# A change to a kernel

A Trainium2 kernel in raw Bass. Each change is traced through the code before it is run; then its result is given, and at the end why.

## The inputs

The reference program's inputs, by name, type and shape:

~~~text
x: float32 [32, 64, 128]
ctx_768: float32 [32, 1601, 96]
L0_xattn_Wq: float32 [128, 128]
L0_xattn_bq: float32 [128]
L0_xattn_Wk: float32 [96, 128]
L0_xattn_bk: float32 [128]
L0_xattn_Wv: float32 [96, 128]
L0_xattn_bv: float32 [128]
L0_xattn_Wo: float32 [128, 128]
L0_xattn_bo: float32 [128]
L0_attn_scale1: float32 [128]
L0_attn_scale2: float32 [128]
L0_attn_wq: float32 [128, 128]
L0_attn_wk: float32 [128, 128]
L0_attn_wv: float32 [128, 128]
L0_attn_wg1: float32 [16, 128]
L0_attn_bg1: float32 [16]
L0_attn_wg2: float32 [128, 16]
L0_attn_bg2: float32 [128]
L0_attn_wog: float32 [128, 128]
L0_attn_bog: float32 [128]
L0_attn_wo: float32 [128, 128]
L0_attn_w_gate: float32 [512, 128]
L0_attn_w_up: float32 [512, 128]
L0_attn_w_down: float32 [128, 512]
L0_ffn_slot_init: float32 [64, 128]
L0_ffn_w1: float32 [256, 64]
L0_ffn_b1: float32 [64]
L0_ffn_w2: float32 [64, 64]
L0_ffn_b2: float32 [64]
L0_ffn_tau: float32 [1]
L0_ffn_Wih: float32 [384, 128]
L0_ffn_Whh: float32 [384, 128]
L0_ffn_bih: float32 [384]
L0_ffn_bhh: float32 [384]
L0_ffn_wq: float32 [128, 32]
L0_ffn_bq: float32 [32]
L0_ffn_wk: float32 [128, 32]
L0_ffn_bk: float32 [32]
L0_ffn_wv: float32 [128, 128]
L0_ffn_bv: float32 [128]
L0_ffn_ln_g: float32 [128]
L0_ffn_ln_b: float32 [128]
L0_ffn_wvp: float32 [128, 128]
L0_ffn_bvp: float32 [128]
L0_ffn_wo: float32 [128, 128]
L0_ffn_bo: float32 [128]
~~~

## The kernel

This version passes the check below. Parts that the changes do not touch are left out, as marked.

~~~python
from contextlib import ExitStack
import numpy as np
import concourse.bass as bass
from concourse import mybir
F32 = mybir.dt.float32
I32 = mybir.dt.int32
ALU = mybir.AluOpType
ACT = mybir.ActivationFunctionType
AX = mybir.AxisListType
P = 128
B, NQ, C = 32, 64, 128
NKV, CKV = 1601, 96
H, D = 16, 8
TOK = B * NQ
CH = 512
NC = TOK // CH
NB = -(-NKV // P)
PAIRS = H // 2
SCALE = D ** -0.5
CLAMP = 10000.0
HID = 4 * C
SLOTS = 64
TOPK = 8
DQ = C // 4
NT = TOK // P
PB = CH // NQ
KCH = [(c * CH, min(CH, NKV - c * CH)) for c in range(-(-NKV // CH))]
KBL = [(i * P, min(P, NKV - i * P)) for i in range(NB)]
UNITS = len(KCH) + 4 + 1
SUM_LOW, SUM_HIGH = 1e-10, 1e30
def pack():
    first = [("x_wq", C, C), ("x_wk", CKV, C), ("x_wv", CKV, C), ("mean", P, P), ("head_mask", P, H),
             ("bias_a", P, 4), ("sel_num", P, 4 * P), ("sel_den", P, 4 * P), ("ident", P, P), ("ones", P, P),
             ("x_wo", C, C)]
    second = [("g_wq", C, C), ("g_wk", C, C), ("g_wv", C, D * C), ("g_wg1", C, 16), ("g_wg2", 16, C),
              ("g_wog", C, C), ("g_wo", C, C), ("w_gate", C, HID), ("w_up", C, HID), ("w_down", C, 4 * C),
              ("head_sum", P, D * P), ("head_mean", P, P), ("bias_b", P, 21), ("w1x", C, 64),
              ("w1s", C, 64), ("w2", 64, SLOTS), ("b2", P, SLOTS), ("wih", C, 3 * C), ("whh", C, 3 * C),
              ("s_wq", C, DQ), ("s_wk", C, DQ), ("s_wv", C, C), ("s_wvp", C, C), ("s_wo", C, C),
              ("slots", C, SLOTS)]
    where, widths = {}, []
    for a, group in enumerate((first, second)):
        col = 0
        for name, rows, cols in group:
            where[name] = (a, col, rows, cols)
            col += cols
        widths.append(col)
    return where, widths
WHERE, WIDTHS = pack()
BIAS_A = ["x_bq", "x_bk", "x_bv", "x_bo"]
BIAS_B = ["scale1", "scale2", "bg1", "bg2", "bog", "b1", "bih_r", "bih_z", "bih_n", "bhh_r", "bhh_z",
          "bhh_n", "s_bq", "s_bk", "s_bv", "ln_g", "ln_b", "s_bvp", "s_bo", "tau", "zero"]
def perceiver(nc, x_t, ctx_t, w_a, w_b, out_t, force_general=False):
    with ExitStack() as stack:
        def sb(name, shape, dt=F32):
            return stack.enter_context(nc.sbuf_tensor(name, shape, dt))
        def sem(name):
            return stack.enter_context(nc.semaphore(name))
        WA = sb("WA", [P, WIDTHS[0]])
        WB = sb("WB", [P, WIDTHS[1]])
        X = sb("X", [P, TOK])
        AT = sb("AT", [P, TOK])
        QT = sb("QT", [P, TOK])
        arena = sb("arena", [P, 13 * TOK])
        small = sb("small", [P, 1024])
        flag = sb("flag", [1, 2], I32)
        PS = stack.enter_context(nc.psum_tensor("PS", [P, 8, CH], F32))
        def w(name):
            a, col, rows, cols = WHERE[name]
            return (WA, WB)[a][0:rows, col:col + cols]
        def bias(name, rows=P):
            group, array, names = (("bias_a", WA, BIAS_A) if name in BIAS_A else ("bias_b", WB, BIAS_B))
            col = WHERE[group][1] + names.index(name)
            return array[0:rows, col:col + 1]
        def slot(k, n=1):
            return arena[:, k * TOK:(k + n) * TOK]
        def chunk(buf, c):
            return buf[:, c * CH:(c + 1) * CH]
        used = [0]
        def carve(cols):
            used[0] += cols
            assert used[0] <= 13 * TOK
            return arena[:, used[0] - cols:used[0]]
        ctx_sb = [carve(NKV)[0:CKV, :] for _ in range(2)]
        k_sb = [carve(NKV) for _ in range(2)]
        v_sb = [carve(NB * PAIRS * 32).rearrange("p (n h m) -> p n h m", n=NB, h=PAIRS) for _ in range(2)]
        q_bd = [carve(H * NQ) for _ in range(2)]
        p_sb = [carve(H * NQ) for _ in range(2)]
        o_sb = [carve(2 * P) for _ in range(2)]
        s_sb = carve(NKV)
        pt_sb = carve(NB * P).rearrange("p (n q) -> p n q", n=NB)
        okay = small[:, 0:64]
        okay_a = small[:, 64:128]
        okay_b = small[:, 128:192]
        recip = small[:, 192:256]
        okay_min = small[:, 256:257]
        row_neg = small[:, 258:259]
        ctx_mean = small[0:CKV, 260:292]
        v_mean = small[:, 292:324]
        real = small[:, 324:388]
        real_all = small[:, 388:452]
        real_min = small[:, 452:453]
        class Signals(dict):
            def __missing__(self, name):
                self[name] = sem(name)
                return self[name]
        s = Signals()
        ctx_in = [sem("ctx_in0"), sem("ctx_in1")]
        PE, V, A, G = nc.tensor, nc.vector, nc.scalar, nc.gpsimd
        eps = sb("eps", [P, 1])
        ps = PS
        NORMS = {
            "norm1": (X, AT, slot(11), slot(12), "mean"),
            "norm2": (X, slot(0), slot(1), slot(2), "mean"),
            "normo": (slot(6), slot(6), slot(7), slot(11), "head_mean"),
            "norm3": (X, slot(0), slot(1), slot(2), "mean"),
            "norms": (slot(9), slot(9), slot(10), slot(11), "mean"),
        }
        ORDER = list(NORMS)
        def base(tag):
            return NC * ORDER.index(tag)
        def norm_ready(tag, c):
            return s["norm_ready"], base(tag) + c + 1
        def norm_pe(pe, tag, src_ready):
            src, dst, centred, square, weight = NORMS[tag]
            for c in range(NC):
                src_ready(c)
                PE.matmul(ps[:, c, :], w(weight), chunk(src, c), start=True, stop=True).then_inc(s["norm_mean"], 1)
            for c in range(NC):
                pe.wait_ge(s["norm_squared"], base(tag) + c + 1)
                PE.matmul(ps[:, c, :], w(weight), chunk(square, c), start=True, stop=True).then_inc(s["norm_var"], 1)
        def norm_act(act, tag):
            src, dst, centred, square, weight = NORMS[tag]
            for c in range(NC):
                act.wait_ge(s["norm_centred"], base(tag) + c + 1)
                A.activation(chunk(square, c), chunk(centred, c), ACT.Square).then_inc(s["norm_squared"], 1)
            for c in range(NC):
                act.wait_ge(s["norm_var"], base(tag) + c + 1)
                A.activation(chunk(square, c), ps[:, c, :], ACT.Sqrt, bias=eps[:, 0:1]).then_inc(s["norm_root"], 1)
        def norm_dve(dve, tag):
            src, dst, centred, square, weight = NORMS[tag]
            for c in range(NC):
                dve.wait_ge(s["norm_mean"], base(tag) + c + 1)
                V.tensor_tensor(chunk(centred, c), chunk(src, c), ps[:, c, :], ALU.subtract)\
                    .then_inc(s["norm_centred"], 1)
            for c in range(NC):
                dve.wait_ge(s["norm_root"], base(tag) + c + 1)
                V.reciprocal(chunk(square, c), chunk(square, c)).then_inc(s["norm_inverse"], 1)
                dve.wait_ge(s["norm_inverse"], base(tag) + c + 1)
                V.tensor_tensor(chunk(dst, c), chunk(centred, c), chunk(square, c), ALU.mult)\
                    .then_inc(s["norm_ready"], 1)
        RMS = {
# ... lines 153 to 155 left out
        def rms_base(tag):
            return NC * list(RMS).index(tag)
        def rms_pe(pe, tag):
            square = RMS[tag][2]
            for c in range(NC):
                pe.wait_ge(s["rms_squared"], rms_base(tag) + c + 1)
                PE.matmul(ps[:, 4 + c, :], w("mean"), chunk(square, c), start=True, stop=True)\
                    .then_inc(s["rms_mean"], 1)
        def rms_act(act, tag, src_ready):
            src, dst, square, scale = RMS[tag]
            for c in range(NC):
                act.wait_ge(*src_ready(c))
                A.activation(chunk(square, c), chunk(src, c), ACT.Square).then_inc(s["rms_squared"], 1)
            for c in range(NC):
                act.wait_ge(s["rms_mean"], rms_base(tag) + c + 1)
                A.activation(chunk(square, c), ps[:, 4 + c, :], ACT.Sqrt).then_inc(s["rms_root"], 1)
        def rms_dve(dve, tag):
            src, dst, square, scale = RMS[tag]
            for c in range(NC):
                dve.wait_ge(s["rms_root"], rms_base(tag) + c + 1)
                V.tensor_scalar(chunk(square, c), chunk(square, c), 1e-6, None, ALU.add).then_inc(s["rms_step"], 1)
                dve.wait_ge(s["rms_step"], 2 * (rms_base(tag) + c) + 1)
                V.reciprocal(chunk(square, c), chunk(square, c)).then_inc(s["rms_step"], 1)
                dve.wait_ge(s["rms_step"], 2 * (rms_base(tag) + c) + 2)
                V.scalar_tensor_tensor(chunk(dst, c), chunk(src, c), bias(scale), chunk(square, c),
                                       ALU.mult, ALU.mult).then_inc(s["rms_ready"], 1)
        def turn(b, i):
            return UNITS * b + 8 + i
        def pe_keys(u, c, bank):
            k0, n = KCH[c]
            return PE.matmul(ps[:, bank, 0:n], w("x_wk"), ctx_sb[u][:, k0:k0 + n], start=True, stop=True)
        def pe_values(u, g, bank):
            for i in range(4 * g, min(4 * g + 4, NB)):
                k0, n = KBL[i]
                o = (i - 4 * g) * P
                mm = PE.matmul(ps[0:n, bank, o:o + P], ctx_sb[u][:, k0:k0 + n], w("x_wv"), start=True, stop=True)
            return mm
        def dve_keys(u, c, bank):
            k0, n = KCH[c]
            return V.tensor_scalar(k_sb[u][:, k0:k0 + n], ps[:, bank, 0:n], bias("x_bk"), None, ALU.add)
        def dve_values(u, g, bank):
            n, rows = (4, P) if g < 3 else (1, KBL[-1][1])
            return V.tensor_copy(v_sb[u][0:rows, 4 * g:4 * g + n, :, 0:16],
                                 ps[0:rows, bank, 0:n * P].rearrange("p (n h m) -> p n h m", n=n, h=PAIRS))
        def pe_finish(u, bank):
            for k, name in enumerate(("sel_num", "sel_den")):
                for i in range(4):
                    r, e = i // 2, i % 2
                    mm = PE.matmul(ps[:, bank, k * NQ:(k + 1) * NQ], w(name)[:, i * P:(i + 1) * P],
                                   o_sb[u][:, r * P + e * NQ:r * P + (e + 1) * NQ], start=(i == 0), stop=(i == 3))
            return mm
        def q_blocks(b, u):
            return G.tensor_tensor(q_bd[u].rearrange("p (h q) -> p h q", h=H),
                                   QT[:, bass.ds(b * NQ, NQ)].unsqueeze(1).broadcast_to([P, H, NQ]),
                                   w("head_mask").unsqueeze(2).broadcast_to([P, H, NQ]), ALU.mult)
        def pe_pv(pe, b, u, i):
            n, par, rows = NB * b + i, (NB * u + i) % 2, KBL[i][1]
            pe.wait_ge(s["exp_done"], n + 3)
            if i == 0:
                pe.wait_ge(s["acc_out"], b + 1)
            for h in range(PAIRS):
                c, r = h % 4, h // 4
                mm = PE.matmul(ps[32 * c:32 * c + 32, 4 + u, r * P:(r + 1) * P], v_sb[u][0:rows, i, h, :],
                               p_sb[par][0:rows, h * P:(h + 1) * P], start=(i == 0 and r == 0),
                               stop=(i == NB - 1), skip_group_check=True)
                if i == NB - 1 and h == 0:
                    mm.then_inc(s["q_free"], 1)
            mm.then_inc(s["pv_done"], 1)
        def pe_next(pe, j, u, i):
            b = 2 * j + u
            if i == 0:
                pe.wait_ge(ctx_in[1 - u], 16 * (j + 1 + u))
            pe.wait_ge(s["turn_out"], turn(b, i) + 1)
            (pe_keys if i < 4 else pe_values)(1 - u, i % 4, 6 + (u + i) % 2).then_inc(s["turn_ps"], 1)
        def pe_batch(pe, j, u, last):
            b = 2 * j + u
            for i in range(NB + 1):
                if i < NB:
                    n, par = NB * b + i, (NB * u + i) % 2
                    if i == 0:
                        pe.wait_ge(s["q_ready"], b + 1)
                        pe.wait_ge(s["turn_out"], turn(b, 0) + 1)
                    pe.wait_ge(s["exp_done"], n + 1)
                    k0, rows = KBL[i]
                    for half in range(2):
                        mm = PE.matmul(ps[0:rows, 2 * par + half, :], k_sb[u][:, k0:k0 + rows],
                                       q_bd[u][:, half * CH:(half + 1) * CH], start=True, stop=True)
                    mm.then_inc(s["score_ps"], 1)
                if i == NB and not last:
                    pe_next(pe, j, u, 7)
                if i >= 1:
                    pe_pv(pe, b, u, i - 1)
                if 1 <= i <= 7 and not last:
                    pe_next(pe, j, u, i - 1)
            t = turn(b, 0 if last else 8)
            pe.wait_ge(s["acc_out"], b + 3)
            pe.wait_ge(s["turn_out"], t + 1)
            pe_finish(u, 6 + u).then_inc(s["turn_ps"], 1)
        def act_batch(act, j, u):
            b = 2 * j + u
            for i in range(NB):
                n, par, rows = NB * b + i, (NB * u + i) % 2, KBL[i][1]
                act.wait_ge(s["score_ps"], n + 1)
                act.wait_ge(s["pv_done"], n + 1)
                A.activation(p_sb[par][0:rows, :].rearrange("p (a n) -> p a n", a=2),
                             ps[0:rows, 2 * par:2 * par + 2, :], ACT.Exp).then_inc(s["exp_done"], 1)
        def dve_batch(dve, j, u, last):
            b = 2 * j + u
            if not last:
                for i in range(8):
                    dve.wait_ge(s["turn_ps"], turn(b, i) + 1)
                    (dve_keys if i < 4 else dve_values)(1 - u, i % 4, 6 + (u + i) % 2).then_inc(s["turn_out"], 1)
            dve.wait_ge(s["pv_done"], NB * b + NB + 2)
            V.tensor_copy(o_sb[u], ps[:, 4 + u, 0:2 * P]).then_inc(s["acc_out"], 1)
            t = turn(b, 0 if last else 8)
            dve.wait_ge(s["turn_ps"], t + 1)
            num, den = ps[:, 6 + u, 0:NQ], ps[:, 6 + u, NQ:2 * NQ]
            V.reciprocal(recip, den).then_inc(s["sum_step"], 1)
            V.tensor_scalar(okay_a, den, SUM_LOW, None, ALU.is_ge).then_inc(s["sum_step"], 1)
            dve.wait_ge(s["sum_step"], 4 * b + 2)
            V.scalar_tensor_tensor(okay_b, den, SUM_HIGH, okay_a, ALU.is_le, ALU.mult).then_inc(s["sum_step"], 1)
            dve.wait_ge(s["sum_step"], 4 * b + 3)
            V.tensor_tensor(okay, okay, okay_b, ALU.mult).then_inc(s["sum_step"], 1)
            V.tensor_tensor(AT[:, bass.ds(b * NQ, NQ)], num, recip, ALU.mult).then_inc(s["turn_out"], 1)
            dve.wait_ge(s["sum_step"], 4 * b + 4)
            dve.wait_ge(s["turn_out"], t + 3)
        def g_load(sp, b):
            sp.wait_ge(s["g_ctx_free"], b + 1)
            sp.dma_start(ctx_sb[0], ctx_t[bass.ds(b, 1), :, :].rearrange("a c k -> (a c) k")).then_inc(s["g_ctx"], 16)
        def g_pe(pe, b):
            pe.wait_ge(s["g_ctx"], 16 * (b + 1))
# ... lines 287 to 289 left out
            for g in range(4):
                pe_values(0, g, 4 + g).then_inc(s["g_v_ps"], 1)
            pe.wait_ge(s["g_q"], b + 1)
            pe.wait_ge(s["g_kv_sb"], 8 * (b + 1))
            for h in range(PAIRS):
                n = PAIRS * b + h
                if h >= 1:
                    pe.wait_ge(s["g_pt"], 4 * n)
                for c, (k0, m) in enumerate(KCH):
                    PE.matmul(ps[:, c, 0:m], q_bd[0][:, h * P:(h + 1) * P], k_sb[0][:, k0:k0 + m],
                              start=True, stop=True).then_inc(s["g_s_ps"], 1)
                pe.wait_ge(s["g_exp"], n + 1)
                for i, (k0, rows) in enumerate(KBL):
                    bank, o = (4 + i // 4, (i % 4) * P) if i < 12 else (3, 0)
                    t = PE.transpose(ps[0:rows, bank, o:o + P], s_sb[:, k0:k0 + rows], w("ident"))
                t.then_inc(s["g_t_ps"], 1)
                pe.wait_ge(s["g_pt"], 4 * (n + 1))
                c, r = h % 4, h // 4
                for i, (k0, rows) in enumerate(KBL):
                    mm = PE.matmul(ps[32 * c:32 * c + 32, 7, r * P:(r + 1) * P], v_sb[0][0:rows, i, h, :],
                                   pt_sb[0:rows, i, :], start=(i == 0 and r == 0), stop=(i == NB - 1),
                                   skip_group_check=True)
                mm.then_inc(s["g_pv"], 1)
            pe.wait_ge(s["g_o"], b + 1)
            pe_finish(0, 6).then_inc(s["g_fin"], 1)
        def g_dve(dve, b):
            for c in range(4):
                dve.wait_ge(s["g_k_ps"], 4 * b + c + 1)
                dve_keys(0, c, c).then_inc(s["g_kv_sb"], 1)
            for g in range(4):
                dve.wait_ge(s["g_v_ps"], 4 * b + g + 1)
                dve_values(0, g, 4 + g).then_inc(s["g_kv_sb"], 1)
            V.tensor_reduce(ctx_mean[:, bass.ds(b, 1)], ctx_sb[0], AX.X, ALU.add).then_inc(s["g_ctx_free"], 1)
            for h in range(PAIRS):
                n = PAIRS * b + h
                for c, (k0, m) in enumerate(KCH):
                    dve.wait_ge(s["g_s_ps"], 4 * n + c + 1)
                    V.tensor_scalar(s_sb[:, k0:k0 + m], ps[:, c, 0:m], CLAMP, -CLAMP, ALU.min, ALU.max)\
                        .then_inc(s["g_clip"], 1)
                dve.wait_ge(s["g_clip"], 4 * (n + 1))
                V.tensor_reduce(row_neg, s_sb, AX.X, ALU.max, negate=True).then_inc(s["g_max"], 1)
                dve.wait_ge(s["g_t_ps"], n + 1)
                for i in range(3):
                    V.tensor_copy(pt_sb[:, 4 * i:4 * i + 4, :],
                                  ps[:, 4 + i, :].rearrange("p (n q) -> p n q", n=4)).then_inc(s["g_pt"], 1)
                rows = KBL[-1][1]
                V.tensor_copy(pt_sb[0:rows, NB - 1, :], ps[0:rows, 3, 0:P]).then_inc(s["g_pt"], 1)
                dve.wait_ge(s["g_pv"], n + 1)
            V.tensor_copy(o_sb[0], ps[:, 7, 0:2 * P]).then_inc(s["g_o"], 1)
            dve.wait_ge(s["g_fin"], b + 1)
            num, den = ps[:, 6, 0:NQ], ps[:, 6, NQ:2 * NQ]
            V.reciprocal(recip, den).then_inc(s["g_step"], 1)
            V.tensor_scalar(real, den, 0.0, None, ALU.is_gt).then_inc(s["g_step"], 1)
            dve.wait_ge(s["g_step"], 3 * b + 2)
            V.tensor_tensor(real_all, real_all, real, ALU.mult).then_inc(s["g_step"], 1)
            dve.wait_ge(s["g_step"], 3 * b + 3)
            V.tensor_tensor(AT[:, bass.ds(b * NQ, NQ)], num, recip, ALU.mult).then_inc(s["g_done"], 1)
            dve.wait_ge(s["g_done"], b + 2)
        def all_rows(dve, values, worst, i):
            V.tensor_reduce(worst, values, AX.X, ALU.min).then_inc(s["worst"], 1)
            dve.wait_ge(s["count_ps"], i + 1)
            V.tensor_copy(flag[:, i:i + 1], ps[0:1, 5, i:i + 1]).then_inc(s["flag_ready"], 1)
        QS = [slot(1), AT[:, :]]
        def by_query(buf):
            return buf.rearrange("p (b t) -> p t b", t=B)
        def gemm(pe, weight, src, banks, done, ready=None, free=None, c0=0, rows=P):
            for c in range(NC):
                if ready is not None:
                    pe.wait_ge(*(ready(c) if callable(ready) else (s[ready], c + 1)))
                if free is not None:
                    pe.wait_ge(s[free], c + 1)
                PE.matmul(ps[0:rows, banks + c, :], weight, chunk(src, c), start=True, stop=True)\
                    .then_inc(s[done], 1)
        def pe_head_sum(pe, v):
            for c in range(NC):
                pe.wait_ge(s["qs"], NC * v + c + 1)
                if v == 0:
                    pe.wait_ge(s["og"], c + 1)
                PE.matmul(ps[:, 4 + c, :], w("head_sum")[:, v * P:(v + 1) * P], chunk(QS[v % 2], c),
                          start=(v == 0), stop=(v == D - 1)).then_inc(s["osum_ps"], 1)
# ... lines 370 to 373 left out
        expo, mask = tiles(slot(5), 0), tiles(slot(5), 1)
# ... lines 375 to 386 left out
        def over_batches(tile):
            return tile.unsqueeze(1).broadcast_to([P, PB, SLOTS])
        block = stack.enter_context(nc.Block())
        HALF = B // 2
        @block.sync
        def _(sp):
            sp.dma_start(X[:, :], x_t).then_inc(s["x_in"], 16)
            sp.dma_start(WA[:, :], w_a).then_inc(s["wa_in"], 16)
            for u in range(2):
                sp.dma_start(ctx_sb[u], ctx_t[u, :, :]).then_inc(ctx_in[u], 16)
            sp.dma_start(WB[:, :], w_b).then_inc(s["wb_in"], 16)
            with sp.Fori(0, HALF - 1) as j:
                for u in range(2):
                    sp.wait_ge(s["turn_ps"], UNITS * (2 * j + u) + 8)
                    sp.dma_start(ctx_sb[u], ctx_t[bass.ds(2 * j + u + 2, 1), :, :].rearrange("a c k -> (a c) k"))\
                        .then_inc(ctx_in[u], 16)
            sp.wait_ge(s["flag_ready"], 1)
            f = sp.value_load(flag[0:1, 0:1])
            with sp.If(f < P):
                with sp.Fori(0, B) as b:
                    g_load(sp, b)
            for c in range(NC):
                sp.wait_ge(s["final"], c + 1)
                sp.dma_start(out_t[:, c * CH:(c + 1) * CH], chunk(AT, c)).then_inc(s["out_done"], 16)
            sp.wait_ge(s["out_done"], 16 * NC)
        @block.gpsimd
        def _(pool):
            for u in range(2):
                G.memset(v_sb[u][:, :, :, 16:32], 1.0).then_inc(s["ones_set"], 1)
            pool.wait_ge(s["q_sb"], NC)
            with pool.Fori(0, HALF) as j:
                for u in range(2):
                    pool.wait_ge(s["q_free"], 2 * j + u + 1)
                    q_blocks(2 * j + u, u).then_inc(s["q_ready"], 1)
            pool.wait_ge(s["flag_ready"], 1)
            f = pool.value_load(flag[0:1, 0:1])
            with pool.If(f < P):
                with pool.Fori(0, B) as b:
                    pool.wait_ge(s["g_done"], b + 1)
                    q_blocks(b, 0).then_inc(s["g_q"], 1)
            for v in range(D):
                for c in range(NC):
                    pool.wait_ge(s["scan"], v + 1)
                    if v >= 2:
                        pool.wait_ge(s["osum_ps"], NC * (v - 2) + c + 1)
                    G.tensor_tensor(chunk(QS[v % 2], c).rearrange("p (t b) -> p t b", b=NQ),
                                    chunk(slot(4), c).rearrange("p (t b) -> p t b", b=NQ),
                                    by_query(slot(11 + v % 2))[:, 8 * c:8 * c + 8, :], ALU.mult)\
                        .then_inc(s["qs"], 1)
            for c in range(NC):
                pool.wait_ge(s["x2"], c + 1)
                G.tensor_tensor(chunk(X, c), chunk(X, c), chunk(slot(10), c), ALU.add).then_inc(s["x12"], 1)
        @block.tensor
        def _(pe):
            PE.sem_inc(s["pv_done"], 2)
            PE.sem_inc(s["q_free"], 2)
            pe.wait_ge(s["wa_in"], 16)
            norm_pe(pe, "norm1", lambda c: pe.wait_ge(s["x_in"], 16))
            gemm(pe, w("x_wq"), AT, 4, "q_ps", ready=lambda c: norm_ready("norm1", c))
            pe.wait_ge(ctx_in[0], 16)
            pe.wait_ge(s["q_sb"], NC)
            for i in range(8):
                pe.wait_ge(s["turn_out"], i + 1)
                (pe_keys if i < 4 else pe_values)(0, i % 4, 6 + i % 2).then_inc(s["turn_ps"], 1)
            pe.wait_ge(s["ones_set"], 2)
            with pe.Fori(0, HALF - 1) as j:
# ... lines 453 to 456 left out
            pe.wait_ge(s["worst"], 1)
            PE.matmul(ps[0:1, 5, 0:1], okay_min, w("ones")[:, 0:1], start=True, stop=True).then_inc(s["count_ps"], 1)
            pe.wait_ge(s["flag_ready"], 1)
            f = pe.value_load(flag[0:1, 0:1])
            with pe.If(f < P):
# ... lines 462 to 464 left out
                PE.matmul(ps[0:1, 5, 1:2], real_min, w("ones")[:, 0:1], start=True, stop=True)\
                    .then_inc(s["count_ps"], 1)
                PE.matmul(ps[:, 4, 0:B], w("x_wv"), ctx_mean, start=True, stop=True).then_inc(s["v_mean_ps"], 1)
            gemm(pe, w("x_wo"), AT, 4, "xo_ps", ready="ao")
            norm_pe(pe, "norm2", lambda c: pe.wait_ge(s["x1"], c + 1))
# ... lines 470 to 476 left out
            for v in range(D):
                for c in range(NC):
# ... lines 479 to 482 left out
                    PE.matmul(ps[:, c, :], w("g_wv")[:, v * P:(v + 1) * P], chunk(slot(3), c),
                              start=True, stop=True).then_inc(s["vv_ps"], 1)
                if v >= 1:
                    pe_head_sum(pe, v - 1)
# ... lines 487 to 490 left out
            for c in range(NC):
                pe.wait_ge(s["rms_ready"], NC + c + 1)
                for m in range(4):
# ... lines 494 to 496 left out
                    PE.matmul(ps[:, k % 2, :], w("w_gate")[:, m * P:(m + 1) * P], chunk(slot(3), c),
                              start=True, stop=True).then_inc(s["gate_ps"], 1)
                    PE.matmul(ps[:, 2 + k % 2, :], w("w_up")[:, m * P:(m + 1) * P], chunk(slot(3), c),
                              start=True, stop=True).then_inc(s["up_ps"], 1)
                for m in range(4):
                    pe.wait_ge(s["hid"], 4 * c + m + 1)
                    mm = PE.matmul(ps[:, 4 + c, :], w("w_down")[:, m * C:(m + 1) * C],
                                   hidden(c)[:, m * CH:(m + 1) * CH], start=(m == 0), stop=(m == 3))
                mm.then_inc(s["down_ps"], 1)
            norm_pe(pe, "norm3", lambda c: pe.wait_ge(s["x3"], c + 1))
            pe.wait_ge(s["slot_sum"], 1)
            PE.matmul(ps[0:64, 4, 0:1], w("w1s"), slot_sum, start=True, stop=True).then_inc(s["hb_ps"], 1)
            pe.wait_ge(s["hb"], 1)
            gemm(pe, w("w1x"), slot(0), 4, "h_ps", ready=lambda c: norm_ready("norm3", c), rows=64)
# ... lines 511 to 596 left out
        def _(act):
# ... lines 598 to 619 left out
            for c in range(NC):
                act.wait_ge(s["og_ps"], c + 1)
                A.activation(chunk(slot(8), c), ps[:, 4 + c, :], ACT.Silu, bias=bias("bog")).then_inc(s["og"], 1)
            act.wait_ge(s["bg2_scaled"], 1)
            for c in range(NC):
                act.wait_ge(s["g2_ps"], c + 1)
                A.activation(by_query(slot(7))[:, 8 * c:8 * c + 8, :],
                             ps[:, c, :].rearrange("p (t b) -> p t b", b=NQ), ACT.Sigmoid,
                             bias=small[:, 463:464], scale=1.0 / 16.0).then_inc(s["decay"], 1)
            for c in range(NC):
                act.wait_ge(s["osum_ps"], NC * (D - 1) + c + 1)
# ... lines 631 to 658 left out
            for c in range(NC):
                act.wait_ge(s["n_in"], c + 1)
                A.activation(chunk(slot(3), c), chunk(slot(3), c), ACT.Tanh, bias=bias("bih_n")).then_inc(s["n"], 1)
            for c in range(NC):
                act.wait_ge(s["sq_ps"], c + 1)
# ... lines 664 to 680 left out
            for c in range(NC):
                act.wait_ge(s["read_ps"], c + 1)
                A.activation(chunk(slot(11), c), ps[:, c, :], ACT.Identity, bias=bias("s_bvp")).then_inc(s["read"], 1)
        @block.vector
        def _(dve):
            V.sem_inc(s["turn_out"], 2)
            V.sem_inc(s["acc_out"], 2)
            V.sem_inc(s["g_ctx_free"], 1)
            V.sem_inc(s["g_done"], 1)
            V.memset(eps[:, :], 1e-5).then_inc(s["eps_set"], 1)
            V.memset(okay, 1.0).then_inc(s["okay_set"], 1)
            V.memset(real_all, 1.0).then_inc(s["okay_set"], 1)
            norm_dve(dve, "norm1")
            for c in range(NC):
                dve.wait_ge(s["q_ps"], c + 1)
                V.tensor_scalar(chunk(QT, c), ps[:, 4 + c, :], bias("x_bq"), SCALE, ALU.add, ALU.mult)\
                    .then_inc(s["q_sb"], 1)
            for i in range(8):
                dve.wait_ge(s["turn_ps"], i + 1)
                (dve_keys if i < 4 else dve_values)(0, i % 4, 6 + i % 2).then_inc(s["turn_out"], 1)
            dve.wait_ge(s["okay_set"], 2)
            with dve.Fori(0, HALF - 1) as j:
                for u in range(2):
                    dve_batch(dve, j, u, False)
            for u in range(2):
                dve_batch(dve, HALF - 1, u, u == 1)
            all_rows(dve, okay, okay_min, 0)
            dve.wait_ge(s["flag_ready"], 1)
            f = dve.value_load(flag[0:1, 0:1])
            with dve.If(f < P):
# ... lines 711 to 713 left out
                dve.wait_ge(s["v_mean_ps"], 1)
                V.tensor_scalar(v_mean, ps[:, 4, 0:B], 1.0 / NKV, None, ALU.mult).then_inc(s["v_mean"], 1)
                dve.wait_ge(s["v_mean"], 1)
                dve.wait_ge(s["flag_ready"], 2)
                nan = dve.value_load(flag[0:1, 1:2])
                with dve.If(nan < P):
                    V.tensor_copy(AT[:, :].rearrange("p (b q) -> p b q", b=B),
                                  v_mean.unsqueeze(2).broadcast_to([P, B, NQ])).then_inc(s["v_mean"], 1)
                    dve.wait_ge(s["v_mean"], 2)
                V.sem_inc(s["g_end"], 1)
            for c in range(NC):
                V.tensor_scalar(chunk(AT, c), chunk(AT, c), bias("x_bv"), None, ALU.add).then_inc(s["ao"], 1)
            for c in range(NC):
                dve.wait_ge(s["xo_ps"], c + 1)
# ... lines 728 to 730 left out
            dve.wait_ge(s["wb_in"], 16)
            V.tensor_scalar(small[:, 463:464], bias("bg2"), 1.0 / 16.0, None, ALU.mult).then_inc(s["bg2_scaled"], 1)
            rms_dve(dve, "rms1")
            for c in range(NC):
# ... lines 735 to 759 left out
            for c in range(NC):
                dve.wait_ge(s["wo_ps"], c + 1)
                V.tensor_tensor(chunk(slot(10), c), chunk(slot(0), c), ps[:, 4 + c, :], ALU.add).then_inc(s["x2"], 1)
            rms_dve(dve, "rms2")
            for c in range(NC):
# ... lines 765 to 773 left out
                dve.wait_ge(s["x12"], c + 1)
                V.tensor_tensor(chunk(X, c), chunk(X, c), ps[:, 4 + c, :], ALU.add).then_inc(s["x3"], 1)
            norm_dve(dve, "norm3")
            V.tensor_reduce(slot_sum, w("slots"), AX.X, ALU.add).then_inc(s["slot_sum0"], 1)
            V.scalar_tensor_tensor(tau_inv, bias("tau"), -1.0, bias("tau"), ALU.mult, ALU.max).then_inc(s["tau"], 1)
            dve.wait_ge(s["tau"], 1)
            V.tensor_scalar(tau_inv, tau_inv, 0.1, None, ALU.add).then_inc(s["tau"], 1)
            dve.wait_ge(s["tau"], 2)
            V.reciprocal(tau_inv, tau_inv).then_inc(s["tau"], 1)
            dve.wait_ge(s["slot_sum0"], 1)
            V.tensor_scalar(slot_sum, slot_sum, 1.0 / SLOTS, None, ALU.mult).then_inc(s["slot_sum"], 1)
            dve.wait_ge(s["hb_ps"], 1)
            V.tensor_tensor(hid_bias, ps[0:64, 4, 0:1], bias("b1", 64), ALU.add).then_inc(s["hb"], 1)
# ... lines 787 to 802 left out
            V.tensor_tensor(mask, logits, replaced, ALU.not_equal).then_inc(s["mask"], 1)
            dve.wait_ge(s["mask"], 1)
            dve.wait_ge(s["expo"], 1)
            V.tensor_tensor(expo, expo, mask, ALU.mult).then_inc(s["mask"], 1)
            dve.wait_ge(s["mask"], 2)
            V.tensor_reduce(row16, expo, AX.X, ALU.add).then_inc(s["mask"], 1)
# ... lines 809 to 836 left out
            for c in range(NC):
                dve.wait_ge(s["gr_ps"], c + 1)
                V.tensor_tensor(part(1, c), rows(c, 4), over_batches(gh[:, 0, :]), ALU.add).then_inc(s["r_in"], 1)
            for c in range(NC):
                dve.wait_ge(s["gz_ps"], c + 1)
                V.tensor_tensor(part(2, c), rows(c, 0), over_batches(gh[:, 1, :]), ALU.add).then_inc(s["z_in"], 1)
            for c in range(NC):
                dve.wait_ge(s["r"], c + 1)
                V.tensor_tensor(part(3, c), part(1, c), over_batches(gh[:, 2, :]), ALU.mult).then_inc(s["rn"], 1)
                dve.wait_ge(s["rn"], c + 1)
                dve.wait_ge(s["gn_ps"], c + 1)
                V.tensor_tensor(part(3, c), part(3, c), rows(c, 4), ALU.add).then_inc(s["n_in"], 1)
            for c in range(NC):
                dve.wait_ge(s["n"], c + 1)
                V.tensor_tensor(part(4, c), over_batches(w("slots")), part(3, c), ALU.subtract).then_inc(s["mix"], 1)
                dve.wait_ge(s["mix"], 2 * c + 1)
                dve.wait_ge(s["z"], c + 1)
                V.tensor_tensor(part(4, c), part(4, c), part(2, c), ALU.mult).then_inc(s["mix"], 1)
                dve.wait_ge(s["mix"], 2 * c + 2)
                V.tensor_tensor(part(5, c), part(4, c), part(3, c), ALU.add).then_inc(s["snew"], 1)
            dve.wait_ge(s["sc_ps"], 1)
            scores = ps[:, 0:2, :].rearrange("p a (i s) -> p (a i) s", s=64)
# ... lines 859 to 862 left out
            dve.wait_ge(s["att_exp"], 1)
            V.tensor_reduce(row16, att_in, AX.X, ALU.add).then_inc(s["att_step"], 1)
            dve.wait_ge(s["att_step"], 2)
            V.reciprocal(row16b, row16).then_inc(s["att_step"], 1)
# ... lines 867 to 872 left out
            for c in range(NC):
                dve.wait_ge(s["comm_ps"], c + 1)
                V.scalar_tensor_tensor(chunk(slot(9), c), ps[:, 4 + c, :], bias("s_bv"), chunk(slot(5), c),
                                       ALU.add, ALU.add).then_inc(s["y"], 1)
            norm_dve(dve, "norms")
            for c in range(NC):
                dve.wait_ge(*norm_ready("norms", c))
                V.tensor_scalar(chunk(slot(10), c), chunk(slot(9), c), bias("ln_g"), bias("ln_b"),
                                ALU.mult, ALU.add).then_inc(s["y2"], 1)
            for c in range(NC):
                dve.wait_ge(s["fin_ps"], c + 1)
                V.scalar_tensor_tensor(chunk(AT, c), ps[:, 4 + c, :], bias("s_bo"), chunk(X, c), ALU.add, ALU.add)\
                    .then_inc(s["final"], 1)
def kernel(**inputs):
# ... lines 887 to 894 left out
    mask = (head[:, None] == np.arange(H)[None, :]).astype(np.float32)
# ... lines 896 to 908 left out
    cols = dict(x_bq=i["L0_xattn_bq"], x_bk=i["L0_xattn_bk"], x_bv=i["L0_xattn_bv"], x_bo=i["L0_xattn_bo"],
                scale1=a("scale1"), scale2=a("scale2"), bg1=a("bg1"), bg2=a("bg2"), bog=a("bog"), b1=f("b1"),
                bih_r=bih[0], bih_z=bih[1], bih_n=bih[2], bhh_r=bhh[0], bhh_z=bhh[1], bhh_n=bhh[2],
                s_bq=f("bq"), s_bk=f("bk"), s_bv=f("bv"), ln_g=f("ln_g"), ln_b=f("ln_b"), s_bvp=f("bvp"),
                s_bo=f("bo"), tau=np.broadcast_to(f("tau"), (P,)), zero=np.broadcast_to(zero, (P,)))
    def columns(names):
        m = np.zeros((P, len(names)), np.float32)
        for n, name in enumerate(names):
            m[:len(cols[name]), n] = cols[name]
        return m
    mats = dict(
        x_wq=i["L0_xattn_Wq"], x_wk=i["L0_xattn_Wk"], x_wv=i["L0_xattn_Wv"], x_wo=i["L0_xattn_Wo"],
        mean=np.full((P, P), 1.0 / C, np.float32), head_mask=mask, bias_a=columns(BIAS_A),
        sel_num=sel_num.reshape(P, -1), sel_den=sel_den.reshape(P, -1), ident=np.eye(P, dtype=np.float32),
        ones=np.ones((P, P), np.float32), g_wq=a("wq").T, g_wk=a("wk").T, g_wv=wv_rep, g_wg1=a("wg1").T,
        g_wg2=a("wg2").T, g_wog=a("wog").T, g_wo=a("wo").T, w_gate=a("w_gate").T, w_up=a("w_up").T,
        w_down=a("w_down").T.reshape(4, P, C).transpose(1, 0, 2).reshape(P, 4 * C),
        head_sum=head_sum.reshape(P, -1), head_mean=np.where(same > 0, np.float32(1.0 / D), np.float32(0)),
        bias_b=columns(BIAS_B), w1x=f("w1")[:C], w1s=f("w1")[C:], w2=f("w2"),
        b2=np.broadcast_to(f("b2"), (P, SLOTS)), wih=f("Wih").T, whh=f("Whh").T, s_wq=f("wq"), s_wk=f("wk"),
        s_wv=f("wv"), s_wvp=f("wvp"), s_wo=f("wo"), slots=f("slot_init").T)
    packed = [np.zeros((P, n), np.float32) for n in WIDTHS]
    for name, (g, col, rows, width) in WHERE.items():
# ... lines 932 to 938 left out
    args = [nc.dram_tensor(k, v.shape, F32, kind="ExternalInput").ap() for k, v in arrays.items()]
    out = nc.dram_tensor("out_t", (C, TOK), F32, kind="ExternalOutput").ap()
# ... lines 941 to 944 left out
~~~

## The check

Each version is built for the chip and then run in the instruction-level simulator with its race detector on. The run must end, and the outputs must be finite and agree with the reference within bounds. A version can fail by a data race, a semaphore race, a deadlock, NaN or inf, wrong values, a read of memory that it has not written, or a refusal by the build. The simulator fills memory that was never written with NaN and refuses most reads of bytes that still belong to an earlier tile. The race detector takes semaphore waits and drains, with what follows from them, as order. Queue order serves between TensorE's matmuls and transposes, except in the row-tile case below; on another engine it does not order a compute instruction's write after an earlier compute instruction's read, whatever the distance. It also counts as data races, when nothing orders them, two engines on one PSUM bank and 32-partition quadrant, reads included; two matmuls from different row tiles of one tiling mode into one bank and quadrant; and two Pool instructions in which different Q7 cores both read or both write the same 16 partitions, the cores being counted from each operand's start partition. A wait on an engine's compute instruction covers its earlier compute instructions. Most reads of SBUF or PSUM bytes last written under another tensor's name are refused, padding included.

## Change 1, to the kernel above

~~~diff
--- before.py
+++ after.py
@@ -3,6 +3,7 @@
 import concourse.bass as bass
 from concourse import mybir
 F32 = mybir.dt.float32
+F16 = mybir.dt.float16
 I32 = mybir.dt.int32
 ALU = mybir.AluOpType
 ACT = mybir.ActivationFunctionType
@@ -26,10 +27,11 @@
 PB = CH // NQ
 KCH = [(c * CH, min(CH, NKV - c * CH)) for c in range(-(-NKV // CH))]
 KBL = [(i * P, min(P, NKV - i * P)) for i in range(NB)]
+NSTACK = 16
 UNITS = len(KCH) + 4 + 1
 SUM_LOW, SUM_HIGH = 1e-10, 1e30
 def pack():
-    first = [("x_wq", C, C), ("x_wk", CKV, C), ("x_wv", CKV, C), ("mean", P, P), ("head_mask", P, H),
+    first = [("x_wq", C, C), ("x_wk", CKV, C), ("x_wv", CKV, C), ("mean", P, P), ("head_mask", P, H), ("row_mask", P, 4),
              ("bias_a", P, 4), ("sel_num", P, 4 * P), ("sel_den", P, 4 * P), ("ident", P, P), ("ones", P, P),
              ("x_wo", C, C)]
     second = [("g_wq", C, C), ("g_wk", C, C), ("g_wv", C, D * C), ("g_wg1", C, 16), ("g_wg2", 16, C),
@@ -61,7 +63,7 @@
         X = sb("X", [P, TOK])
         AT = sb("AT", [P, TOK])
         QT = sb("QT", [P, TOK])
-        arena = sb("arena", [P, 13 * TOK])
+        arena = sb("arena", [P, 14 * TOK])
         small = sb("small", [P, 1024])
         flag = sb("flag", [1, 2], I32)
         PS = stack.enter_context(nc.psum_tensor("PS", [P, 8, CH], F32))
@@ -79,16 +81,28 @@
         used = [0]
         def carve(cols):
             used[0] += cols
-            assert used[0] <= 13 * TOK
+            assert used[0] <= 14 * TOK
             return arena[:, used[0] - cols:used[0]]
+        def halves(cols):
+            return carve(cols // 2).bitcast(F16)
         ctx_sb = [carve(NKV)[0:CKV, :] for _ in range(2)]
-        k_sb = [carve(NKV) for _ in range(2)]
+        k_parts = halves(2 * NKV).rearrange("p (a k) -> p a k", a=2)
+        k_stack0 = used[0]
+        k_stack = [halves(4 * NKV).rearrange("p (g k) -> p g k", g=4) for _ in range(2)]
+        k_stack1 = used[0]
         v_sb = [carve(NB * PAIRS * 32).rearrange("p (n h m) -> p n h m", n=NB, h=PAIRS) for _ in range(2)]
-        q_bd = [carve(H * NQ) for _ in range(2)]
+        q_stack = halves(4 * TOK).rearrange("p (g t) -> p g t", g=4)
+        q_bd = [halves(H * NQ).rearrange("p (g h q) -> p g h q", g=4, h=4) for _ in range(2)]
         p_sb = [carve(H * NQ) for _ in range(2)]
         o_sb = [carve(2 * P) for _ in range(2)]
+        fast_end = used[0]
+        q_parts = halves(2 * TOK).rearrange("p (a t) -> p a t", a=2)
+        used[0] = k_stack0
+        gk_sb = carve(NKV)
+        gq_bd = carve(H * NQ)
         s_sb = carve(NKV)
         pt_sb = carve(NB * P).rearrange("p (n q) -> p n q", n=NB)
+        assert used[0] <= k_stack1
         okay = small[:, 0:64]
         okay_a = small[:, 64:128]
         okay_b = small[:, 128:192]
@@ -110,7 +124,7 @@
         eps = sb("eps", [P, 1])
         ps = PS
         NORMS = {
-            "norm1": (X, AT, slot(11), slot(12), "mean"),
+            "norm1": (X, AT, slot(6), slot(7), "mean"),
             "norm2": (X, slot(0), slot(1), slot(2), "mean"),
             "normo": (slot(6), slot(6), slot(7), slot(11), "head_mean"),
             "norm3": (X, slot(0), slot(1), slot(2), "mean"),
@@ -190,9 +204,23 @@
                 o = (i - 4 * g) * P
                 mm = PE.matmul(ps[0:n, bank, o:o + P], ctx_sb[u][:, k0:k0 + n], w("x_wv"), start=True, stop=True)
             return mm
-        def dve_keys(u, c, bank):
+        def dve_keys(dve, c, bank, stacked, high):
             k0, n = KCH[c]
-            return V.tensor_scalar(k_sb[u][:, k0:k0 + n], ps[:, bank, 0:n], bias("x_bk"), None, ALU.add)
+            hi, lo = k_parts[:, 0, k0:k0 + n], k_parts[:, 1, k0:k0 + n]
+            if stacked is not None and c == 0:
+                dve.wait_ge(s["k_stacked"], stacked)
+            V.tensor_scalar(hi, ps[:, bank, 0:n], bias("x_bk"), None, ALU.add).then_inc(s["k_high"], 1)
+            dve.wait_ge(s["k_high"], high)
+            V.scalar_tensor_tensor(lo, ps[:, bank, 0:n], bias("x_bk"), hi, ALU.add, ALU.subtract)\
+                .then_inc(s["turn_out"], 1)
+        def g_keys(c):
+            k0, n = KCH[c]
+            return V.tensor_scalar(gk_sb[:, k0:k0 + n], ps[:, c, 0:n], bias("x_bk"), None, ALU.add)
+        def sp_stack(u):
+            for g in range(4):
+                for c in range(4):
+                    nc.sync.dma_start(k_stack[u][32 * c:32 * c + 32, g, :], k_parts[32 * g:32 * g + 32, c % 2, :])\
+                        .then_inc(s["k_stacked"], 16)
         def dve_values(u, g, bank):
             n, rows = (4, P) if g < 3 else (1, KBL[-1][1])
             return V.tensor_copy(v_sb[u][0:rows, 4 * g:4 * g + n, :, 0:16],
@@ -205,7 +233,10 @@
                                    o_sb[u][:, r * P + e * NQ:r * P + (e + 1) * NQ], start=(i == 0), stop=(i == 3))
             return mm
         def q_blocks(b, u):
-            return G.tensor_tensor(q_bd[u].rearrange("p (h q) -> p h q", h=H),
+            return G.tensor_tensor(q_bd[u], q_stack[:, :, bass.ds(b * NQ, NQ)].unsqueeze(2).broadcast_to([P, 4, 4, NQ]),
+                                   w("row_mask").unsqueeze(1).unsqueeze(3).broadcast_to([P, 4, 4, NQ]), ALU.mult)
+        def g_q_blocks(b):
+            return G.tensor_tensor(gq_bd.rearrange("p (h q) -> p h q", h=H),
                                    QT[:, bass.ds(b * NQ, NQ)].unsqueeze(1).broadcast_to([P, H, NQ]),
                                    w("head_mask").unsqueeze(2).broadcast_to([P, H, NQ]), ALU.mult)
         def pe_pv(pe, b, u, i):
@@ -235,11 +266,13 @@
                     if i == 0:
                         pe.wait_ge(s["q_ready"], b + 1)
                         pe.wait_ge(s["turn_out"], turn(b, 0) + 1)
+                        pe.wait_ge(s["k_stacked"], 16 * NSTACK * (b + 1))
                     pe.wait_ge(s["exp_done"], n + 1)
                     k0, rows = KBL[i]
-                    for half in range(2):
-                        mm = PE.matmul(ps[0:rows, 2 * par + half, :], k_sb[u][:, k0:k0 + rows],
-                                       q_bd[u][:, half * CH:(half + 1) * CH], start=True, stop=True)
+                    for g in range(4):
+                        mm = PE.matmul(ps[0:rows, 2 * par + g // 2, (g % 2) * 256:(g % 2 + 1) * 256],
+                                       k_stack[u][:, g, k0:k0 + rows],
+                                       q_bd[u][:, g, :, :].rearrange("p h q -> p (h q)"), start=True, stop=True)
                     mm.then_inc(s["score_ps"], 1)
                 if i == NB and not last:
                     pe_next(pe, j, u, 7)
@@ -264,7 +297,10 @@
             if not last:
                 for i in range(8):
                     dve.wait_ge(s["turn_ps"], turn(b, i) + 1)
-                    (dve_keys if i < 4 else dve_values)(1 - u, i % 4, 6 + (u + i) % 2).then_inc(s["turn_out"], 1)
+                    if i < 4:
+                        dve_keys(dve, i, 6 + (u + i) % 2, 16 * NSTACK * (b + 1), 4 * (b + 1) + i + 1)
+                    else:
+                        dve_values(1 - u, i % 4, 6 + (u + i) % 2).then_inc(s["turn_out"], 1)
             dve.wait_ge(s["pv_done"], NB * b + NB + 2)
             V.tensor_copy(o_sb[u], ps[:, 4 + u, 0:2 * P]).then_inc(s["acc_out"], 1)
             t = turn(b, 0 if last else 8)
@@ -296,7 +332,7 @@
                 if h >= 1:
                     pe.wait_ge(s["g_pt"], 4 * n)
                 for c, (k0, m) in enumerate(KCH):
-                    PE.matmul(ps[:, c, 0:m], q_bd[0][:, h * P:(h + 1) * P], k_sb[0][:, k0:k0 + m],
+                    PE.matmul(ps[:, c, 0:m], gq_bd[:, h * P:(h + 1) * P], gk_sb[:, k0:k0 + m],
                               start=True, stop=True).then_inc(s["g_s_ps"], 1)
                 pe.wait_ge(s["g_exp"], n + 1)
                 for i, (k0, rows) in enumerate(KBL):
@@ -315,7 +351,7 @@
         def g_dve(dve, b):
             for c in range(4):
                 dve.wait_ge(s["g_k_ps"], 4 * b + c + 1)
-                dve_keys(0, c, c).then_inc(s["g_kv_sb"], 1)
+                g_keys(c).then_inc(s["g_kv_sb"], 1)
             for g in range(4):
                 dve.wait_ge(s["g_v_ps"], 4 * b + g + 1)
                 dve_values(0, g, 4 + g).then_inc(s["g_kv_sb"], 1)
@@ -394,12 +430,23 @@
             sp.dma_start(WA[:, :], w_a).then_inc(s["wa_in"], 16)
             for u in range(2):
                 sp.dma_start(ctx_sb[u], ctx_t[u, :, :]).then_inc(ctx_in[u], 16)
+            sp.wait_ge(s["q_parted"], 2 * NC)
+            for g in range(4):
+                for c in range(4):
+                    sp.dma_start(q_stack[32 * c:32 * c + 32, g, :], q_parts[32 * g:32 * g + 32, c // 2, :])\
+                        .then_inc(s["q_stacked"], 16)
+            sp.wait_ge(s["turn_out"], 4 + 2)
+            sp_stack(0)
             sp.dma_start(WB[:, :], w_b).then_inc(s["wb_in"], 16)
             with sp.Fori(0, HALF - 1) as j:
                 for u in range(2):
+                    sp.wait_ge(s["turn_out"], UNITS * (2 * j + u) + 8 + 4 + 2)
+                    sp_stack(1 - u)
                     sp.wait_ge(s["turn_ps"], UNITS * (2 * j + u) + 8)
                     sp.dma_start(ctx_sb[u], ctx_t[bass.ds(2 * j + u + 2, 1), :, :].rearrange("a c k -> (a c) k"))\
                         .then_inc(ctx_in[u], 16)
+            sp.wait_ge(s["turn_out"], UNITS * (B - 2) + 8 + 4 + 2)
+            sp_stack(1)
             sp.wait_ge(s["flag_ready"], 1)
             f = sp.value_load(flag[0:1, 0:1])
             with sp.If(f < P):
@@ -413,7 +460,7 @@
         def _(pool):
             for u in range(2):
                 G.memset(v_sb[u][:, :, :, 16:32], 1.0).then_inc(s["ones_set"], 1)
-            pool.wait_ge(s["q_sb"], NC)
+            pool.wait_ge(s["q_stacked"], 16 * NSTACK)
             with pool.Fori(0, HALF) as j:
                 for u in range(2):
                     pool.wait_ge(s["q_free"], 2 * j + u + 1)
@@ -423,7 +470,7 @@
             with pool.If(f < P):
                 with pool.Fori(0, B) as b:
                     pool.wait_ge(s["g_done"], b + 1)
-                    q_blocks(b, 0).then_inc(s["g_q"], 1)
+                    g_q_blocks(b).then_inc(s["g_q"], 1)
             for v in range(D):
                 for c in range(NC):
                     pool.wait_ge(s["scan"], v + 1)
@@ -695,9 +742,17 @@
                 dve.wait_ge(s["q_ps"], c + 1)
                 V.tensor_scalar(chunk(QT, c), ps[:, 4 + c, :], bias("x_bq"), SCALE, ALU.add, ALU.mult)\
                     .then_inc(s["q_sb"], 1)
+                dve.wait_ge(s["q_sb"], c + 1)
+                V.tensor_copy(chunk(q_parts[:, 0, :], c), chunk(QT, c)).then_inc(s["q_parted"], 1)
+                dve.wait_ge(s["q_parted"], 2 * c + 1)
+                V.tensor_tensor(chunk(q_parts[:, 1, :], c), chunk(QT, c), chunk(q_parts[:, 0, :], c), ALU.subtract)\
+                    .then_inc(s["q_parted"], 1)
             for i in range(8):
                 dve.wait_ge(s["turn_ps"], i + 1)
-                (dve_keys if i < 4 else dve_values)(0, i % 4, 6 + i % 2).then_inc(s["turn_out"], 1)
+                if i < 4:
+                    dve_keys(dve, i, 6 + i % 2, None, i + 1)
+                else:
+                    dve_values(0, i % 4, 6 + i % 2).then_inc(s["turn_out"], 1)
             dve.wait_ge(s["okay_set"], 2)
             with dve.Fori(0, HALF - 1) as j:
                 for u in range(2):
@@ -918,7 +973,7 @@
         return m
     mats = dict(
         x_wq=i["L0_xattn_Wq"], x_wk=i["L0_xattn_Wk"], x_wv=i["L0_xattn_Wv"], x_wo=i["L0_xattn_Wo"],
-        mean=np.full((P, P), 1.0 / C, np.float32), head_mask=mask, bias_a=columns(BIAS_A),
+        mean=np.full((P, P), 1.0 / C, np.float32), head_mask=mask, row_mask=mask[:32, :4][np.arange(P) % 32], bias_a=columns(BIAS_A),
         sel_num=sel_num.reshape(P, -1), sel_den=sel_den.reshape(P, -1), ident=np.eye(P, dtype=np.float32),
         ones=np.ones((P, P), np.float32), g_wq=a("wq").T, g_wk=a("wk").T, g_wv=wv_rep, g_wg1=a("wg1").T,
         g_wg2=a("wg2").T, g_wog=a("wog").T, g_wo=a("wo").T, w_gate=a("w_gate").T, w_up=a("w_up").T,
~~~

### Trace

**Step 1. Hunks, in order.**
- Constants: `F16`, `NSTACK = 16`; `row_mask` (4 columns) joins WA.
- `arena` and the `carve` limit go from 13 to 14 TOK. `halves` gives fp16 views.
- Carving: `k_parts`, `k_stack[2]`, `v_sb`, `q_stack`, fp16 `q_bd`, `p_sb`, `o_sb`, `q_parts`. Then `gk_sb`, `gq_bd`, `s_sb`, `pt_sb` lie over `k_stack`.
- `norm1` scratch moves from slots 11, 12 to slots 6, 7.
- `dve_keys` writes two fp16 parts, with `k_high`, `k_stacked`, `turn_out`. New `g_keys` and `sp_stack`.
- `q_blocks` reads `q_stack` and `row_mask`; `g_q_blocks` keeps the old form.
- `pe_batch`: `k_stacked` wait, and four 256-column matmuls in place of two of 512.
- `dve_batch` and the first eight units call the new keys; the general path uses `gk_sb` and `gq_bd`.
- SP: q stacking, k stacking, new `turn_out` waits. Pool waits on `q_stacked`. DVE writes `q_parts`. Host packs `row_mask`.

**Step 2. Space and arena columns.** SBUF in bytes: arena 114688, WA 1944·4 = 7776, WB 5925·4 = 23700, X/AT/QT 24576, small 4096, eps and flag 12. That totals 174848, far below about 208 KiB.

In fp32 columns:
- `ctx_sb` 0..3202
- `k_parts` 3202..4803
- `k_stack` 4803..11207
- `v_sb[0]` 11207..14535 and `v_sb[1]` 14535..17863 (13·8·32 = 3328 each)
- `q_stack` ..21959
- `q_bd` ..22983
- `p_sb` ..25031
- `o_sb` ..25543
- `q_parts` ..27591, below 28672

The general overlay is 4803 + 1601 + 1024 + 1601 + 1664 = 10693, below `k_stack1` = 11207. Both asserts hold.

**Step 3. Who else uses slots 6 and 7 during norm1?** Slot 6 is columns 12288..14336 and slot 7 is 14336..16384. Both lie wholly within `v_sb`, 11207..17863. In the old layout `v_sb` was 6404..13060 and the carving ended at 20933, so slots 11 and 12 (22528..26624) were free. The move places the scratch on live buffers.

The first writer of `v_sb` is Pool: `G.memset(v_sb[u][:, :, :, 16:32], 1.0)`, the first instructions of its stream, with no wait before them. DVE writes slot 6 in `norm_dve`: `V.tensor_tensor(chunk(centred, c), ...)`, waiting only on `norm_mean`. PE raises that after `wa_in` and `x_in`. Neither those DMAs nor the mean matmul waits on `ones_set`. Its printed waiter is PE's `pe.wait_ge(s["ones_set"], 2)`, after the q gemm and the first eight units.

Concrete bytes: `v_sb[0]` column 12288 is offset 1081 = 33·32 + 25, inside a 16:32 group. Pool writes 1.0 there and DVE's chunk 0 writes `X - mean` there. Does any edge run from memset to DVE write, or back? The memset waits on nothing, so nothing orders it after. DVE's earlier instructions are its own sem_incs and memsets, so nothing orders it before. A hidden ACT wait could not help, because centring precedes ACT's square in the chain. This is an unordered write against write on every schedule.

**Step 4. What if memset happens first?** DVE and ACT then overwrite the ones in columns 12288..16384. `dve_values` writes only `0:16` of each group, so the ones would not return and the denominators would be wrong. If the memset lands during norm1 it corrupts `centred`. The overlap is thus harmful too, but wrong values would be a later symptom.

**Step 5. K pipeline counts.** `turn_out` starts at 2, and four initial keys make 6, matching `4 + 2`. In batch b, four more keys make 9b + 14, matching `UNITS * (2*j+u) + 8 + 4 + 2`. `k_stacked` gains 16·16 = 256 per `sp_stack`. There is one initial stack, 30 in the loop and one last, 32 in all; PE wants 256(b+1), ending at 256·32.

Can DVE overwrite `k_parts` while DMAs read it? At c == 0 it waits for 256(b+1), all stacks issued so far, so partial increments cannot mislead it. `k_high` wants 4(b+1)+i+1, which counts the four initial ones; the first trip b=0, i=0 wants 5. The middle trip b=15, i=2 wants 67 and the last b=30, i=3 wants 128. Each agrees.

**Step 6. Reuse of `k_stack[1-u]`.** PE's key matmuls for b+1 follow the scores of b-1 in its order, and SP waits for DVE's keys produced from those matmuls, so the new stack lands after the old scores. This closes. No deadlock cycle appears: SP's stack 0 needs only the first four keys, whose PE work needs `ctx_in[0]` and `q_sb`, both independent of that stack.

**Step 7. Q pipeline.** `q_parted` rises twice per chunk; DVE waits 2c+1 before subtracting, and SP waits 8. Pool waits 256 on `q_stacked`, which implies all of them. `q_parts` 25543..27591 overlaps nothing in norm1. Chunks c pair `c % 2` of k with `c // 2` of q, covering all four products. `row_mask` repeats the four heads of 8 rows per 32.

**Step 8. Legality.** DMAs move fp16 to fp16, so no cast falls on HWDGE. The score matmuls have both operands fp16, 256 fp32 output columns within one bank, and no accumulation, so each start clears only bits. DVE's `hi` and `lo` go to SBUF. Pool's operands have three free dims and lie in SBUF. `key` reads of PSUM wait on `turn_ps`. In the general path `gk_sb` over `k_stack` comes after the flag, which follows all PE batches. The middle of `g_pe` and `kernel` are partly left out and are not judged.

**Step 9. Weighing.** The new stacking is consistently counted. The `norm1` move to slots 6 and 7 makes DVE's centred write collide with Pool's unordered memset of `v_sb`, near the kernel's start, on every schedule. A data race is forecast; the lost ones would follow as wrong values only if the race went unreported.

Verdict before the run: it fails with a data race (chance of passing: 4 in 100).

### Result

The version failed with a data race.

~~~text
RaceCondition: Single-core race (core 0)
WRITE(arena) without proper synchronization with prior op WRITE(arena) which is Pool instruction #5, but this WRITE is only synchronized with Pool instructions through #4.
Prior Instruction I-214 :  PL Memset out=[dt.float32@arena_set+11223:[[28672, 128], [32, 104], [1, 16]]] mode=Const constant=1065353216  update:S[ones_set]++1
Current Instruction I-3035 : DVE TensorTensor wait:S[norm_mean]>=1 out=[dt.float32@arena_set+12288:[[28672, 128], [1, 512]]] in=[dt.float32@X_set:[[2048, 128], [1, 512]], dt.float32@PS_set:[[4096, 128], [1, 512]]] op=AluOpType.subtract  update:S[norm_centred]++1
~~~

## Trying a fix

Step 3 found this fault. The message's DVE write at `arena` column 12288 is `norm1` chunk 0, and Pool's `I-214` is the `v_sb[0]` ones memset from 11223. The repair needs scratch outside memory live then: slots 3 and 4, 6144..10240, lie wholly in unused `k_stack`.

~~~diff
--- before.py
+++ after.py
@@ -125,5 +125,5 @@
         ps = PS
         NORMS = {
-            "norm1": (X, AT, slot(6), slot(7), "mean"),
+            "norm1": (X, AT, slot(3), slot(4), "mean"),
             "norm2": (X, slot(0), slot(1), slot(2), "mean"),
             "normo": (slot(6), slot(6), slot(7), slot(11), "head_mean"),
~~~

Columns 6144..10240 miss `ctx_sb`, `k_parts` and `v_sb`. Their next writer is `sp_stack(0)`, which waits for `turn_out` 6, raised by DVE after its whole `norm_dve`; the ACT and PE accesses feed that chain through `norm_root`. No space or count changes. The remaining risk is a second fault in the fp16 stacking or the general overlay, or in left-out lines, hidden so far by the early stop. Chance of passing: 86 in 100.

The patched version passed the check.

The run confirms that `norm1` on `slot(3)` and `slot(4)` closes the race and that the fp16 stacking passes with it; the patched version was not run on a chip. The patch cures the fault: it separates the bytes, adds no wait and gives up no part of the change. No other printed place needs mending. The positions stay fixed numbers, which no assert ties to `k_stack`. One sentence before the run needs correcting: `sp_stack(0)` is the next writer only of columns 6144..8005, where `k_stack[0]` ends. Columns 8005..10240 lie in `k_stack[1]`, whose next writer is the first `sp_stack(1)`; SP issues it after a wait for `turn_out` 14, which also follows `norm_dve`, so that order holds too.

## Why change 1 failed

The rule that decides the case is in the message: the DVE write is synchronized with Pool only through #4, and the memset is #5. In the kernel before the change no wait ordered the two either. Separate bytes protected them: carving ended at 20933, below `slot(11)` at 22528.

A chip could be harmed: engines run unsynchronized, per the Trainium skill's architecture page. If the memset comes first, norm1 destroys ones that `dve_values` (`0:16`) never restores; if it overlaps norm1, it can corrupt the centred data. Not run.

The trace in hindsight. The forecast was right, by the real cause. Step 3 decided it and holds. Recounted and agreeing: columns to 27591, 174848 bytes, offset 1081, `turn_out` 9b + 14, `k_high` 5, 67 and 128, and 32 stacks. The patched version keeps the stacking, so its pass supports the closures in steps 5 to 8 as far as the check runs those lines; whether it entered the general path, which depends on `flag`, is not shown. Step 4's lost ones were not run; they are a consequence of the same overlap, and the patched version lacks it. `g_pe` and `kernel` were partly left out and rightly not judged.

To carry over. When a change re-carves a shared arena, recompute the column range of every fixed-position scratch slot against the new buffers, and look for early unwaited writes, such as a memset of constants, inside that range.
